# A change to a kernel

A Trainium2 kernel in raw Bass. Each change is traced through the code before it is run; then its result is given, and at the end why.

## The inputs

From the reference program:

~~~python
kernel_name = 'mk_xattn_ffn_d2_seqx_r4_0d88ba'
~~~

The reference program's inputs, by name, type and shape:

~~~text
x: float32 [16, 256, 256]
ctx_1024: float32 [16, 120, 256]
L0_ffn_w_gate: float32 [1024, 256]
L0_ffn_w_up: float32 [1024, 256]
L0_ffn_w_down: float32 [256, 1024]
L1_xattn_Wq1: float32 [256, 512]
L1_xattn_Wk1: float32 [256, 512]
L1_xattn_Wv1: float32 [256, 512]
L1_xattn_Wk2: float32 [256, 512]
L1_xattn_Wv2: float32 [256, 512]
L1_xattn_Wo: float32 [512, 256]
L1_xattn_bo: float32 [256]
L1_ffn_phi_w: float32 [2048, 256]
L1_ffn_phi_b: float32 [2048]
L1_ffn_expert_w: float32 [64, 256, 256]
L1_ffn_expert_b: float32 [64, 256]
~~~

## The kernel

This version passes the check below. Parts that the changes do not touch are left out, as marked.

~~~python
from contextlib import ExitStack
import concourse.bass as bass
from concourse import mybir
ALU = mybir.AluOpType
ACT = mybir.ActivationFunctionType
F32 = mybir.dt.float32
F16 = mybir.dt.float16
BF16 = mybir.dt.bfloat16
AX = mybir.AxisListType
P = 128
B, S, D = 16, 256, 256
T = B * S // P
DC = D // P
I = 120
INNER = 1024
HEADS, DH = 8, 64
HD = HEADS * DH
KEYS = S + I
NE, PS = 64, 32
# ... lines 20 to 25 stand in the diff
LANES = 8
STEPS = I + BLK - 1
UNROLL = 6
class Steps:
    def __init__(self, eng, sem):
        self.eng, self.sem, self.n = eng, sem, 0
    def did(self, ins):
        ins.then_inc(self.sem, 1)
        self.n = self.n + 1
    def seen(self):
        self.eng.wait_ge(self.sem, self.n)
    def then(self, ins):
        self.did(ins)
        self.seen()
    def rounds(self, start, i, each):
        self.n = start + i * each
# ... lines 42 to 52 left out
    own.then(dve.scalar_tensor_tensor(out=var, in0=var, scalar=1.0 / D, in1=tmp, op0=ALU.mult, op1=ALU.add))
# ... lines 54 to 59 left out
def staged(eng, n, *stages, unroll=2):
    deepest = max(lag for lag, _ in stages)
    head = -(-(deepest + unroll) // unroll) * unroll
    def static(j):
        for lag, body in stages:
            b = j - lag
            if 0 <= b < n:
                body(b, b % unroll, b // unroll, b >= unroll)
    for j in range(head):
        static(j)
    with eng.Fori(head // unroll, n // unroll) as i:
        for at in range(unroll):
            for lag, body in stages:
                body(unroll * i + (at - lag), (at - lag) % unroll, i + (at - lag) // unroll, True)
    for j in range(n, n + deepest):
        static(j)
def late(b, least):
    return not isinstance(b, int) or b >= least
def block_width(k):
    return min(BW, S - k * BW)
def program(nc, x, ctx, ctxT, w_gateT, w_upT, w_downT, wq1, wk1, wv1, wk2, wv2, wo, bo, phiT, phi_b,
            expert_w, expert_b, ident_c, lane_start_c, path_end_c, head_sel_c, consts, out, stop):
    cost_d = nc.dram_tensor("cost_d", [B, I, S], F32, kind="Internal").ap()
    path_d = nc.dram_tensor("path_d", [B, I, S], F32, kind="Internal").ap()
    with ExitStack() as top:
        resid = top.enter_context(nc.sbuf_tensor("resid", [P, T, D], F32))
        ident = top.enter_context(nc.sbuf_tensor("ident", [P, P], F32))
        psum = top.enter_context(nc.psum_tensor("psum", [P, 8, 512], F32))
        ps = [psum[:, i, :] for i in range(8)]
        mv = top.enter_context(nc.sbuf_tensor("mv", [P, T, 2], F32))
# ... lines 90 to 100 stand in the diff
        done = top.enter_context(nc.semaphore("out_written"))
        with nc.Block() as block:
            @block.sync
            def _(sp):
                sp.dma_start(out.rearrange("b (h p) d -> p (b h) d", p=P), resid[:]).then_inc(done, 16)
                sp.wait_ge(done, 16)
# ... lines 107 to 113 left out
def rstd_of(own, dve, roots, nth, var, root, rstd, tmp):
    var_ready, root_ready = roots
# ... lines 116 to 118 left out
    own.then(dve.reciprocal(rstd, root))
    own.then(dve.tensor_tensor(tmp, rstd, rstd, ALU.mult))
# ... lines 121 to 127 stand in the diff
        def sem(name):
            return c.enter_context(nc.semaphore(name))
        ones = sb("ones", [P, I])
# ... lines 131 to 133 left out
        xn = sb("xn", [P, 2, 2, D])
        xnT = sb("xnT", [P, 2, DC, S])
# ... lines 136 to 141 stand in the diff
        d2 = sb("d2", [P, 2, S])
        root = sb("root", [P, 2, S])
        dist = sb("dist", [P, 2, S])
        cost = sb("cost", [P, STEPS, BW])
        acc = sb("acc", [P, STEPS + 1, BW + 1])
        row = sb("row", [P, 2, BW + 1])
        least = sb("least", [P, BW])
        pick = sb("pick", [P, STEPS, 2, BW], BF16)
        left = sb("left", [P, STEPS, BW + 1], BF16)
        tie = sb("tie", [P, STEPS, BW], BF16)
        marks = sb("marks", [P, 2, BW + 1])
# ... lines 153 to 160 stand in the diff
        ones_set, cost_set = sem("ones_set"), sem("cost_set")
        xn_ready, xnT_psum, xnT_ready = sem("xn_ready"), sem("xnT_psum"), sem("xnT_ready")
        dots_psum, aa_ready, d2_ready, root_ready, dist_ready = (
            sem("dots_psum"), sem("aa_ready"), sem("d2_ready"), sem("root_ready"), sem("dist_ready"))
        cost_out, cost_in = [sem(f"cost_out{n}") for n in range(2)], sem("cost_in")
        row_ready, row_saved, mark_ready, mark_saved = (
# ... lines 167 to 172 stand in the diff
        def skewed_costs(eng, half):
            eng.wait_ge(cost_set, 1)
            for par in range(2):
                eng.wait_ge(cost_out[par], 16 * B // 2)
            for k in range(half, BLK, 2):
                w = block_width(k)
                eng.dma_start(cost[BLK - 1 - k:P:LANES, k:k + I, 0:w],
                              cost_d[:, :, k * BW:k * BW + w]).then_inc(cost_in, 16)
        def store_paths(eng, half):
            eng.wait_ge(mark_saved, STEPS)
            for k in range(half, BLK, 2):
                w = block_width(k)
                eng.dma_start(path_d[:, :, k * BW:k * BW + w],
                              path[BLK - 1 - k:P:LANES, k:k + I, 0:w]).then_inc(path_out, 16)
        with nc.Block() as block:
            @block.sync
            def _(sp):
                for q in range(4):
                    sp.dma_start(resid[:, 8 * q:8 * q + 8, :],
                                 x.rearrange("b (h p) d -> p (b h) d", p=P)[:, 8 * q:8 * q + 8, :]).then_inc(x_in, 16)
                sp.dma_start(ident[:], ident_c).then_inc(consts_in, 16)
                sp.dma_start(row[:, 0, 0:1], lane_start_c).then_inc(start_in, 16)
                sp.dma_start(inflow[:], path_end_c).then_inc(start_in, 16)
                sp.dma_start(ctx_all[:], ctx.rearrange("b i d -> i b d")).then_inc(ctx_in, 16)
                def load(b, par, r, again):
                    if again:
                        sp.wait_ge(dots_psum, b - 1)
# ... lines 200 to 205 stand in the diff
                    sp.dma_start(masks[:, QB * n:QB * (n + 1), :],
                                 path_d[QB * n:QB * (n + 1)].rearrange("b i s -> i b s")).then_inc(mask_in[n], 16)
            @block.gpsimd
            def _(pool):
                pool.memset(cost[:], BIG).then_inc(cost_set, 1)
                def store(b, par, r, again):
# ... lines 212 to 217 stand in the diff
                pe.wait_ge(ones_set, 1)
                def turn(b, par, r, again):
# ... lines 220 to 225 left out
                def products(b, par, r, again):
                    pe.wait_ge(ctxT_in[par], (r + 1) * 16)
                    pe.wait_ge(xnT_ready, (b + 1) * 2)
                    if again:
                        pe.wait_ge(d2_ready, b - 1)
# ... lines 231 to 248 left out
            def _(act):
                rstd_root(act, roots, 1, mv[:, :, 1], rroot[:])
                def transposed(b, par, r, again):
                    act.wait_ge(xnT_psum, b + 1)
                    act.activation(xnT[:, par].rearrange("p c s -> p (c s)"), xt_ps[par], ACT.Copy).then_inc(xnT_ready, 1)
                    act.activation(xsq[:, par].rearrange("p c s -> p (c s)"), xt_ps[par], ACT.Square).then_inc(xnT_ready, 1)
                def square_root(b, par, r, again):
                    if again:
                        act.wait_ge(dist_ready, b - 1)
                    act.wait_ge(d2_ready, b + 1)
                    act.activation(root[0:I, par, :], d2[0:I, par, :], ACT.Sqrt).then_inc(root_ready, 1)
                staged(act, B, (0, transposed), (1, square_root))
                skewed_costs(act, 1)
                act.wait_ge(row_ready, 1)
                act.activation(acc[:, 0, :], row[:, 0, :], ACT.Copy).then_inc(row_saved, 1)
                with act.Fori(0, STEPS // UNROLL) as i:
                    for n in range(UNROLL):
                        act.wait_ge(row_ready, UNROLL * i + n + 2)
                        act.activation(acc[:, UNROLL * i + n + 1, :], row[:, 1 - n % 2, :], ACT.Copy).then_inc(row_saved, 1)
                with act.Fori(0, STEPS // UNROLL) as i:
                    for n in range(UNROLL):
                        act.wait_ge(mark_ready, UNROLL * i + n + 1)
                        act.activation(path[:, STEPS - 1 - n - UNROLL * i, :], marks[:, n % 2, 1:], ACT.Copy).then_inc(mark_saved, 1)
                store_paths(act, 1)
            @block.vector
            def _(dve):
                own = Steps(dve, dve_steps)
                dve.memset(ones[:], 1.0).then_inc(ones_set, 1)
                dve.wait_ge(x_in, 64)
# ... lines 278 to 283 left out
                def normalise(b, par, r, again):
                    if again:
                        dve.wait_ge(xnT_psum, b - 1)
                    for h in range(2):
                        t = 2 * b + h
                        dve.tensor_scalar(xn[:, par, h, :], resid[:, t, :], mv[:, t, 0:1], rstd[:, bass.ds(t, 1)],
                                          ALU.subtract, ALU.mult).then_inc(xn_ready, 1)
                sums, newton = Steps(dve, sum_steps), Steps(dve, newton_steps)
                dve.wait_ge(ctx_in, 16)
                for b in range(B):
                    if b:
                        dve.wait_ge(aa_ready, b)
                    dve.tensor_tensor_reduce(csq[:], ctx_all[:, b, :], ctx_all[:, b, :], 1.0, 0.0,
                                             ALU.mult, ALU.add, aa[:, b:b + 1]).then_inc(aa_ready, 1)
# ... lines 298 to 303 stand in the diff
                    sums.then(dve.scalar_tensor_tensor(out=s, in0=dot_ps[par][0:I, 0:S], scalar=-2.0, in1=s,
                                                       op0=ALU.mult, op1=ALU.add))
                    dve.tensor_scalar(d2[0:I, par, :], s, 0.0, None, ALU.max).then_inc(d2_ready, 1)
                def distances(b, par, rnd, again):
                    newton.rounds(0, b, 5)
                    d, r, s, y = (d2[0:I, par, :], root[0:I, par, :], scr[0:I, 1, :], scr[0:I, 2, :])
                    dve.wait_ge(d2_ready, b + 1)
# ... lines 311 to 313 left out
                    newton.did(dve.tensor_tensor(s, r, r, ALU.mult))
                    newton.then(dve.tensor_scalar(y, r, 1e-18, 2.0, ALU.max, ALU.mult))
                    newton.did(dve.tensor_tensor(s, d, s, ALU.subtract))
                    newton.then(dve.reciprocal(y, y))
                    newton.then(dve.tensor_tensor(s, s, y, ALU.mult))
# ... lines 319 to 325 stand in the diff
                dve.wait_ge(start_in, 32)
                own.seen()
# ... lines 328 to 348 left out
                dve.wait_ge(row_saved, STEPS + 1)
# ... lines 350 to 380 left out
                def add(b, par, r, again):
                    dve.wait_ge(gathered, b + 1)
                    both = resid[:, bass.ds(2 * b, 2), :].rearrange("p h d -> p (h d)")
                    dve.tensor_tensor(both, both, xt_ps[par], ALU.add).then_inc(resid_ready, 1)
                    hold(dve, resid_ready, b + 1)
# ... lines 386 to 399 stand in the diff
        identb = sb("f_identb", [P, P], BF16)
        wabs = sb("wabs", [P, 3])
# ... lines 402 to 412 left out
        h = sb("f_h", [P, 2, INNER])
        hr = sb("f_hr", [P, 2, INNER])
        hq = sb("f_hq", [P, 2, INNER], BF16)
        hqT = sb("f_hqT", [P, 2, INNER], BF16)
        magic = sb("f_magic", [P, 1])
# ... lines 418 to 424 stand in the diff
        hr_ready, hq_ready, hq_psum, hqT_ready = sem("hr_ready"), sem("hq_ready"), sem("hq_psum"), sem("hqT_ready")
        down_psum, resid_new, magic_set = sem("down_psum"), sem("resid_new"), sem("magic_set")
        a_steps, b_steps = sem("f_a_steps"), sem("f_b_steps")
        gate_ps = psum[:, 0:2, :].rearrange("p a n -> p (a n)")
        up_ps = psum[:, 2:4, :].rearrange("p a n -> p (a n)")
        xq_ps = psum[:, 4, :].bitcast(BF16)
# ... lines 431 to 441 stand in the diff
                    if again:
                        pool.wait_ge(hq_psum, b - 1)
                    pool.wait_ge(hr_ready, b + 1)
                    pool.tensor_tensor(hq[:, par, :], hr[:, par, :], magic[:].to_broadcast([P, INNER]),
                                       ALU.subtract).then_inc(hq_ready, 1)
                pool.memset(magic[:], ROUND).then_inc(magic_set, 1)
                pool.wait_ge(magic_set, 1)
                pairs(pool, T, settle)
            @block.tensor
            def _(pe):
                pe.wait_ge(w_ones, 1)
                pe.wait_ge(setup, 4)
                pe.matmul(psum[:, 7, 0:3], ones[:], wabs[:], start=True, stop=True).then_inc(w_sums, 1)
# ... lines 455 to 486 left out
            def _(act):
                rstd_root(act, roots, 2, mv[:, :, 1], rroot[:])
                def first(b, par, r, again):
                    act.wait_ge(xq_psum, b + 1)
                    act.activation(xqT[:, par, :], xq_ps[:, 0:D], ACT.Copy).then_inc(xqT_ready, 1)
                    act.wait_ge(wide_psum, b + 1)
                    act.activation(silu[:, par, :], gate_ps, ACT.Silu, scale=ad[:, par, 0:1]).then_inc(silu_ready, 1)
                def second(b, par, r, again):
                    act.wait_ge(hq_psum, b + 1)
                    act.activation(hqT[:, par, :], hq_ps, ACT.Copy).then_inc(hqT_ready, 1)
                staged(act, T, (0, first), (1, second))
            @block.vector
            def _(dve):
# ... lines 500 to 507 stand in the diff
                dve.wait_ge(w_sums, 1)
                one.then(dve.tensor_scalar(wmean[:], psum[:, 7, 0:3], 1.0 / (D * INNER), 1e-5, ALU.mult, ALU.max))
                one.then(dve.reciprocal(wscale[:], wmean[:]))
                for n in range(3):
                    one.then(dve.tensor_scalar(w_t[n][:], w_f[n][:], wscale[:, n:n + 1], ROUND, ALU.mult, ALU.add))
# ... lines 513 to 515 left out
                def quantise(b, par, r, again):
# ... lines 517 to 528 left out
                    dve.tensor_scalar(xq[:, par, :], xr[:, par, :], ROUND, 127.0, ALU.subtract, ALU.min).then_inc(xq_ready, 1)
# ... lines 530 to 542 left out
                def add(b, par, r, again):
                    dve.wait_ge(down_psum, b + 1)
                    dve.scalar_tensor_tensor(out=resid[:, b, :], in0=down_ps[par], scalar=hd[:, par, :], in1=resid[:, b, :],
                                             op0=ALU.mult, op1=ALU.add).then_inc(resid_new, 1)
# ... lines 547 to 557 stand in the diff
        def sb(name, shape, dt=F32):
# ... lines 559 to 566 stand in the diff
        sel = sb("sel", [2 * HEADS, HEADS * P], BF16)
        identb = sb("identb", [P, P], BF16)
        rstd, rtmp, rroot = sb("rstd", [P, T]), sb("rtmp", [P, T]), sb("rroot", [P, T])
        xn = sb("xn", [P, 2, 2, D])
        xTh, xTl = sb("xTh", [P, DC, S], F16), sb("xTl", [P, DC, S], F16)
# ... lines 572 to 578 left out
        shiftT = sb("shiftT", [2 * HEADS, 2, S], BF16)
        probs = sb("probs", [P, 2, 2 * KT, S])
# ... lines 581 to 587 stand in the diff
        xn_ready, xt_psum, xTh_ready, xTl_ready = sem("xn_ready"), sem("xt_psum"), sem("xTh_ready"), sem("xTl_ready")
        q_psum, k_psum, v_psum, qh_ready, kh_ready = sem("q_psum"), sem("k_psum"), sem("v_psum"), sem("qh_ready"), sem("kh_ready")
# ... lines 590 to 597 left out
        simA_ps = psum[:, 3:5, 0:KEYS]
        pv_ps = psum[:, 5, 0:4 * VW].rearrange("p (g n) -> p g n", n=VW)
        bank = [psum[:, 6, :], psum[:, 7, :]]
        shift_ps = psum[:, 3, :].bitcast(BF16)[0:2 * HEADS, 0:S]
# ... lines 602 to 609 stand in the diff
                sp.dma_start(sel_f[:], head_sel_c).then_inc(w_in, 16)
                def load(b, par, r, again):
                    if again:
                        sp.wait_ge(cTl_ready, b - 1)
                    sp.dma_start(ctxTb[:, par], ctxT[b].rearrange("(c p) i -> p c i", p=P)).then_inc(ctx_in[par], 16)
# ... lines 615 to 640 stand in the diff
                        pe.wait_ge(bank_free[0], 5 * b)
                    if late(b, 3):
# ... lines 643 to 648 left out
                def product(dst, lhs, rhs, last=True):
                    for k in range(DC):
                        for n, (a, c) in enumerate(((0, 0), (0, 1), (1, 0))):
                            ins = pe.matmul(dst, lhs(a, k), rhs(c, k), start=(k == 0 and n == 0), stop=(k == DC - 1 and n == 2))
# ... lines 653 to 660 stand in the diff
                        pe.wait_ge(bank_free[1], 5 * b)
                    for n in range(2):
# ... lines 663 to 683 left out
                def turn_output(b, par, r, again):
                    pe.wait_ge(o_ready, PAIRS * (b + 1))
                    for g in range(2):
                        pe.wait_ge(bank_free[g], 5 * (min(b + 3, B) if isinstance(b, int) else b + 3))
# ... lines 688 to 715 left out
                def score(b, par, h, j):
                    lane, m = slice(64 * (h % 2), 64 * (h % 2) + 64), h // 2
                    slot = SLOT[h % 2][j]
                    dst = unit_ps[slot // 2][0:rows[j], (slot % 2) * S:(slot % 2 + 1) * S]
# ... lines 720 to 722 left out
                    pe.matmul(dst, kh[lane, par, m, keys], ql[lane, par, m, :], start=False, stop=False)
                    return pe.matmul(dst, kl[lane, par, m, keys], qh[lane, par, m, :], start=False, stop=True)
                def unit_free(b, p, n):
                    if late(UNITS * b + 3 * p + n, 3):
                        pe.wait_ge(exp_ready, UNITS * b + 3 * p + n - 2)
# ... lines 728 to 733 stand in the diff
                        unit_free(b, p, 0)
                        score(b, par, 2 * p, 0)
# ... lines 736 to 772 left out
                    heads += [(1, values(p - 1))] * (p > 0) + [(2, turn_output)] * (p == 1)
                staged(pe, B, (0, turn), (1, shifts), (2, values(PAIRS - 1)), (0, project), *heads)
# ... lines 775 to 780 stand in the diff
                    act.wait_ge(ctx_in[par], 16 * (r + 1))
                    act.activation(cTh[:, par], ctxTb[:, par], ACT.Copy).then_inc(cTh_ready, 1)
                    act.wait_ge(xt_psum, b + 1)
                    act.activation(xTh[:].rearrange("p c s -> p (c s)"), bank[0], ACT.Copy).then_inc(xTh_ready, 1)
                def projected(b, par, r, again):
                    for n in range(2):
                        act.wait_ge(q_psum, 2 * b + n + 1)
                        act.activation(qh[:, par, 2 * n:2 * n + 2, :].rearrange("p m s -> p (m s)"), bank[1 - n],
                                       ACT.Copy, scale=1.0 / WS).then_inc(qh_ready, 1)
                    for m in range(HEADS // 2):
                        act.wait_ge(k_psum, 4 * b + m + 1)
                        act.activation(kh[:, par, m, :], bank[1 - m % 2][:, 0:KEYS], ACT.Copy, scale=1.0 / WS).then_inc(kh_ready, 1)
                    if late(b, 2):
                        act.wait_ge(pv_psum, PAIRS * (b - 1))
                    for j in range(KT):
                        act.wait_ge(v_psum, KT * b + j + 1)
                        act.activation(v[0:rows[j], par, j, :, 0:DH],
                                       bank[1 - j % 2][0:rows[j], :].rearrange("p (h d) -> p h d", d=DH),
                                       ACT.Copy, scale=1.0 / WS).then_inc(bank_free[1 - j % 2], 1)
                def turned_output(b, par, r, again):
                    for n in range(2):
                        act.wait_ge(oT_psum, 2 * b + n + 1)
                        act.activation(oT[:, 2 * n:2 * n + 2, :].rearrange("p m s -> p (m s)"), bank[n], ACT.Copy).then_inc(oT_ready, 1)
# ... lines 804 to 813 left out
                def shifted(b, par, r, again):
                    act.wait_ge(shift_psum, b + 1)
                    act.activation(shiftT[:, par, :], shift_ps, ACT.Copy).then_inc(shiftT_ready, 1)
                exps = [(1, exponentials(p)) for p in range(PAIRS)]
                staged(act, B, (0, turned), (1, shifted), (0, projected), *exps[:2], (2, turned_output), *exps[2:])
            @block.vector
            def _(dve):
                own = Steps(dve, own_steps)
                dve.memset(v[:, :, :, :, DH:VW], 1.0).then_inc(setup, 1)
# ... lines 823 to 830 stand in the diff
                    for h in range(2):
                        dve.tensor_scalar(xn[:, par, h, :], resid[:, 2 * b + h, :], mv[:, 2 * b + h, 0:1],
                                          rstd[:, bass.ds(2 * b + h, 1)], ALU.subtract, ALU.mult).then_inc(xn_ready, 1)
                def less(out, psum_of, high):
                    return dve.scalar_tensor_tensor(out=out, in0=psum_of, scalar=1.0 / WS, in1=high, op0=ALU.mult, op1=ALU.subtract)
                def low_x(b, par, r, again):
                    dve.wait_ge(xTh_ready, b + 1)
                    flat = [x[:].rearrange("p c s -> p (c s)") for x in (xTh, xTl)]
                    dve.tensor_tensor(flat[1], bank[0], flat[0], ALU.subtract).then_inc(xTl_ready, 1)
# ... lines 840 to 854 left out
                def split(b, par, r, again):
# ... lines 856 to 860 left out
                    dve.scalar_tensor_tensor(out=shift[:, par, :, HEADS:], in0=top[:, par], scalar=-1.0,
                                             in1=shift[:, par, :, 0:HEADS], op0=ALU.mult, op1=ALU.subtract).then_inc(shift_ready, 1)
                def normal(p):
                    def body(b, par, r, again):
# ... lines 865 to 869 left out
                        for u in range(2):
                            ins = dve.tensor_tensor(o[:, par, :, (2 * p + u) * DH:(2 * p + u + 1) * DH],
# ... lines 872 to 888 left out
def moe(nc, psum, resid, mv, stats, ident, roots, phiT, phi_b, expert_w, expert_b, consts, out):
    PHI = 64.0
    Q = 4
    QS = SLOTS // Q
    QE = NE // Q
    ST = SLOTS // P
# ... lines 895 to 897 left out
    GW = GT * P
    with ExitStack() as outer:
        def sb(name, shape, dt=F32):
            return outer.enter_context(nc.sbuf_tensor("m_" + name, shape, dt))
        def sem(name):
            return outer.enter_context(nc.semaphore("m_" + name))
# ... lines 904 to 922 left out
        LT = 3
# ... lines 924 to 928 left out
        with nc.Block() as block:
            @block.sync
            def _(sp):
                sp.dma_start(selC_f[:], consts["selC"]).then_inc(c_in, 16)
                sp.dma_start(sel_sum[:], consts["sel_sum"]).then_inc(c_in, 16)
                rows = out.rearrange("b (h p) d -> p (b h) d", p=P)
                def store(b, par, r, again):
                    sp.wait_ge(y_added, 2 * b + 2)
                    sp.dma_start(rows[:, bass.ds(GT * b, GT), :], resid[:, bass.ds(GT * b, GT), :]).then_inc(stored, 16)
                pairs(sp, G, store)
                sp.wait_ge(stored, 16 * G)
            @block.tensor
            def _(pe):
                pe.wait_ge(c_in, 32)
                pe.wait_ge(selC_ready, 1)
                def logits(s):
                    def body(b, par, r, again):
                        if late(ST * b + s, LT):
                            pe.wait_ge(ex_ready, ST * b + s - LT + (2 if par == 0 and s < 2 else 1))
                        dst, slots, toks = lt_ps[(ST * par + s) % LT], slice(s * P, (s + 1) * P), bass.ds(GW * b, GW)
# ... lines 949 to 952 left out
                        pe.matmul(dst, selC[:], shiftC[:, toks], start=False, stop=True).then_inc(lt_psum, 1)
# ... lines 954 to 978 left out
            def _(act):
                def exponential(s):
                    def body(b, par, r, again):
                        act.wait_ge(lt_psum, ST * b + s + 1)
                        if late(b, 2):
                            act.wait_ge(cl_ready, ST * (b - 2) + s + 1)
                        act.activation(e[:, par, s, :], lt_ps[(ST * par + s) % LT], ACT.Exp, bias=phib_col[:, s:s + 1],
                                       scale=1.0 / PHI).then_inc(ex_ready, 1)
                    return body
                def high(s):
                    def body(b, par, r, again):
                        act.wait_ge(norm_ready, ST * b + s + 1)
                        if late(ST * b + s, 4):
                            act.wait_ge(y_step, ST * b + s - 3)
                        act.activation(ch[:, s % 4, :], e[:, par, s, :], ACT.Copy).then_inc(ch_ready, 1)
                    return body
                steps = []
                for s in range(ST):
                    steps += [behind(3, s, high), (0, exponential(s))]
                staged(act, G, *steps)
            @block.gpsimd
            def _(pool):
                def low(s):
                    def body(b, par, r, again):
                        pool.wait_ge(ch_ready, ST * b + s + 1)
                        pool.tensor_tensor(cl[:, s % 4, :], e[:, par, s, :], ch[:, s % 4, :], ALU.subtract).then_inc(cl_ready, 1)
                    return body
                staged(pool, G, *[(0, low(s)) for s in range(ST)])
            @block.vector
            def _(dve):
                dve.wait_ge(c_in, 32)
                dve.tensor_copy(selC[:], selC_f[:]).then_inc(selC_ready, 1)
                def accumulate(s):
                    def body(b, par, r, again):
# ... lines 1013 to 1020 left out
                        ins = dve.tensor_tensor(total[:, s % 2, :], before, e[:, par, s, :], ALU.add)
                        ins.then_inc(tot_ready, 2 if s == 1 else 1)
                    return body
                def normalise(s):
# ... lines 1025 to 1041 left out
def gather_slots(nc, psum, resid, mv, stats, ident, roots, phiT, phi_b, expert_w, expert_b, consts,
                 xTh, xTl, ph, pl, shiftC, phib_col, yh, yl, PHI, Q, QS, QE, ST, EP):
    with ExitStack() as c:
        def sb(name, shape, dt=F32):
            return c.enter_context(nc.sbuf_tensor("g_" + name, shape, dt))
        def sem(name):
            return c.enter_context(nc.semaphore("g_" + name))
        slots_in = sb("slots_in", [P, DC, SLOTS])
        cmax = sb("cmax", [P, T, Q, PS])
        with ExitStack() as c1:
            def sb1(name, shape, dt=F32):
                return c1.enter_context(nc.sbuf_tensor("g_" + name, shape, dt))
# ... lines 1054 to 1071 left out
            w_in, parts_in, setup = sem("w_in"), sem("parts_in"), sem("setup")
# ... lines 1073 to 1085 left out
            with nc.Block() as block:
                @block.sync
                def _(sp):
                    sp.dma_start(phi_f[:], phiT.rearrange("(c p) n -> p c n", p=P)).then_inc(w_in, 16)
                    sp.dma_start(pb_row, phi_b).then_inc(w_in, 16)
                    sp.dma_start(selD_f[:], consts["selD"]).then_inc(w_in, 16)
                    sp.dma_start(phib_col[:], consts["phi_b_col"]).then_inc(w_in, 16)
                    sp.wait_ge(parts_ready, 3)
                    for n in range(3):
                        sp.dma_start(pb3[n:n + 1, :], pb_parts[n]).then_inc(parts_in, 16)
                @block.tensor
                def _(pe):
# ... lines 1098 to 1106 left out
                    pe.wait_ge(setup, 3)
                    pe.wait_ge(phi_ready, 2)
                    pe.wait_ge(parts_in, 48)
                    with pe.Fori(0, Q) as q:
                        def logits(t, slot, r, again):
# ... lines 1112 to 1114 left out
                            dst, toks, cols = log_ps[slot], bass.ds(t * P, P), bass.ds(q * QS, QS)
# ... lines 1116 to 1119 left out
                            pe.matmul(dst, ones3[:], pb3[:, cols], start=False, stop=True).then_inc(log_psum, 1)
# ... lines 1121 to 1126 left out
                        def gather(t, slot, r, again):
# ... lines 1128 to 1132 left out
                            for k in range(DC):
                                high = xh[:, t, k * P:(k + 1) * P]
# ... lines 1135 to 1145 left out
                def _(act):
                    rstd_root(act, roots, 4, mv[:, :, 1], rroot[:])
                    def highs(b, par, r, again):
                        hold(act, xn_ready, b + 1)
                        act.activation(xh[:, b, :], xn[:, par, :], ACT.Copy).then_inc(xh_ready, 1)
                        hold(act, x_psum, b + 1)
                        act.activation(xTh[:, :, bass.ds(b * P, P)], x_ps[par].rearrange("p (c t) -> p c t", c=DC),
                                       ACT.Copy).then_inc(xTh_ready, 1)
                    pairs(act, T, highs)
                    with act.Fori(0, Q) as q:
                        def take_tops(t, slot, r, again):
                            act.wait_ge(spT_psum, T * q + t + 1)
                            act.activation(spT[:, slot % 2, :], spT_ps[0:2 * QE, 0:P], ACT.Copy).then_inc(spT_ready, 1)
# ... lines 1159 to 1164 left out
                        def high(t, slot, r, again):
# ... lines 1166 to 1169 left out
                            act.activation(dh[:, slot, :], e[:, slot, :], ACT.Copy).then_inc(dh_ready, 1)
                        staged(act, T, (0, take_tops), (0, exponential), (1, high), unroll=4)
                @block.gpsimd
                def _(pool):
                    with pool.Fori(0, Q) as q:
                        def product(t, slot, r, again):
                            u = T * q + t
                            pool.wait_ge(einv_ready, u + 1)
                            pool.tensor_tensor(e[:, slot, :].rearrange("p (n s) -> p n s", s=PS),
                                               e[:, slot, :].rearrange("p (n s) -> p n s", s=PS),
                                               einv[:, slot % 2, :].unsqueeze(2).to_broadcast([P, QE, PS]),
                                               ALU.mult).then_inc(dn_ready, 1)
                        def low(t, slot, r, again):
                            pool.wait_ge(dh_ready, T * q + t + 1)
                            pool.tensor_tensor(dl[:, slot, :], e[:, slot, :], dh[:, slot, :], ALU.subtract).then_inc(dl_ready, 1)
                        staged(pool, T, (0, product), (1, low), unroll=4)
                @block.vector
                def _(dve):
                    own = Steps(dve, own_steps)
                    dve.sem_inc(slot_taken, 1)
                    dve.memset(ones3[:], 1.0).then_inc(setup, 1)
                    dve.tensor_copy(identb[:], ident[:]).then_inc(setup, 1)
                    moments(own, dve, stats, mv, rtmp[:])
                    rstd_of(own, dve, roots, 4, mv[:, :, 1], rroot[:], rstd[:], rtmp[:])
                    def parts(b, par, r, again):
# ... lines 1195 to 1198 left out
                        dve.tensor_scalar(xn[:, par, :], resid[:, b, :], mv[:, b, 0:1], rstd[:, bass.ds(b, 1)],
                                          ALU.subtract, ALU.mult).then_inc(xn_ready, 1)
# ... lines 1201 to 1252 left out
def experts(nc, psum, ident, roots, slots_in, cmax, expert_w, expert_b, consts, shiftC, yh, yl, Q, ST, EP):
    RING = 4
    with ExitStack() as c:
        def sb(name, shape, dt=F32):
            return c.enter_context(nc.sbuf_tensor("x_" + name, shape, dt))
        def sem(name):
            return c.enter_context(nc.semaphore("x_" + name))
# ... lines 1260 to 1274 left out
        w_in = [sem(f"w_in{n}") for n in range(RING)]
        b_in, setup, own_steps = sem("b_in"), sem("setup"), sem("own_steps")
# ... lines 1277 to 1281 left out
        with nc.Block() as block:
            @block.sync
            def _(sp):
                sp.dma_start(esel[:], consts["esel"]).then_inc(b_in, 16)
                def load(s, slot, r, again):
                    if late(s, RING):
                        sp.wait_ge(y_psum, s - RING + 1)
                    sp.dma_start(bias[:, slot, :], expert_b[bass.ds(EP * s, EP), :]).then_inc(w_in[slot], 16)
                    for j in range(EP):
                        sp.dma_start(w[:, slot, j], expert_w[EP * s + j].rearrange("(c p) n -> p c n", p=P)).then_inc(w_in[slot], 16)
                staged(sp, ST, (0, load), unroll=RING)
            @block.tensor
            def _(pe):
# ... lines 1295 to 1331 left out
            def _(act):
# ... lines 1333 to 1362 left out
            def _(dve):
# ... lines 1364 to 1378 left out
                def normalise(s, par, r, again):
# ... lines 1380 to 1389 left out
def kernel(**inputs):
# ... lines 1391 to 1398 left out
    arrays = {
# ... lines 1400 to 1408 left out
        "head_sel_c": np.kron(np.tile(np.eye(HEADS, dtype=f32), (2, 1)), np.ones((1, P), f32)),
# ... lines 1410 to 1427 left out
~~~

## The check

Each version is built for the chip and then run in the instruction-level simulator with its race detector on. The run must end, and the outputs must be finite and agree with the reference within bounds. A version can fail by a data race, a semaphore race, a deadlock, NaN or inf, wrong values, a read of memory that it has not written, or a refusal by the build. The simulator fills memory that was never written with NaN and refuses most reads of bytes that still belong to an earlier tile. The race detector takes semaphore waits and drains, with what follows from them, as order. Queue order serves between TensorE's matmuls and transposes, except in the row-tile case below; on another engine it does not order a compute instruction's write after an earlier compute instruction's read, whatever the distance. It also counts as data races, when nothing orders them, two engines on one PSUM bank and 32-partition quadrant, reads included; two matmuls from different row tiles of one tiling mode into one bank and quadrant; and two Pool instructions in which different Q7 cores both read or both write the same 16 partitions, the cores being counted from each operand's start partition. A wait on an engine's compute instruction covers its earlier compute instructions. Most reads of SBUF or PSUM bytes last written under another tensor's name are refused, padding included.

## Change 1, to the kernel above

~~~diff
--- before.py
+++ after.py
@@ -20,6 +20,7 @@
 SLOTS = NE * PS
 LN_EPS = 1e-5
 BIG = 1e30
+WS = 64.0
 ROUND = 12582912.0
 BLK = 7
 BW = 37
@@ -90,11 +91,18 @@
         stats = top.enter_context(nc.sbuf_tensor("stats", [P, T, 6], F32))
         x_in = top.enter_context(nc.semaphore("x_in"))
         roots = [top.enter_context(nc.semaphore(name)) for name in ("var_ready", "std_ready")]
-        align(nc, ps, resid, mv, stats, ident, roots, x_in, x, ctx, ctxT, ident_c, lane_start_c, path_end_c, cost_d, path_d)
-        if stop != 1:
-            ffn(nc, psum, resid, mv, stats, ident, roots, w_gateT, w_upT, w_downT)
-        if stop not in (1, 2):
-            attention(nc, psum, resid, mv, stats, ident, roots, ctxT, wq1, wk1, wv1, wk2, wv2, wo, bo, head_sel_c)
+        with ExitStack() as for_attention:
+            w_parts = [[for_attention.enter_context(nc.sbuf_tensor(f"w_{n}_{part}", [P, DC, HD], F16)) for part in "hl"]
+                       for n in range(5)]
+            with ExitStack() as for_ffn:
+                w_f = [for_ffn.enter_context(nc.sbuf_tensor(f"w{n}_f", [P, DC * INNER], F32)) for n in range(3)]
+                w_in = for_ffn.enter_context(nc.semaphore("ffn_w_in"))
+                align(nc, ps, resid, mv, stats, ident, roots, x_in, x, ctx, ctxT, ident_c, lane_start_c, path_end_c,
+                      cost_d, path_d, (w_gateT, w_upT, w_downT), w_f, w_in, (wq1, wk1, wv1, wk2, wv2), w_parts)
+                if stop != 1:
+                    ffn(nc, psum, resid, mv, stats, ident, roots, w_f, w_in)
+            if stop not in (1, 2):
+                attention(nc, psum, resid, mv, stats, ident, roots, ctxT, w_parts, wo, bo, head_sel_c)
         if stop == 0:
             moe(nc, psum, resid, mv, stats, ident, roots, phiT, phi_b, expert_w, expert_b, consts, out)
             return
@@ -121,7 +129,8 @@
     own.then(dve.tensor_tensor(tmp, tmp, var, ALU.mult))
     own.then(dve.tensor_scalar(tmp, tmp, -0.5, 1.5, ALU.mult, ALU.add))
     own.then(dve.tensor_tensor(rstd, rstd, tmp, ALU.mult))
-def align(nc, ps, resid, mv, stats, ident, roots, x_in, x, ctx, ctxT, ident_c, lane_start_c, path_end_c, cost_d, path_d):
+def align(nc, ps, resid, mv, stats, ident, roots, x_in, x, ctx, ctxT, ident_c, lane_start_c, path_end_c, cost_d, path_d,
+          ffn_w, w_f, w_in, attention_w, w_parts):
     with ExitStack() as c:
         def sb(name, shape, dt=F32):
             return c.enter_context(nc.sbuf_tensor(name, shape, dt))
@@ -136,6 +145,7 @@
         xsq = sb("xsq", [P, 2, DC, S])
         ctx_all = sb("ctx_all", [I, B, D])
         ctxTb = sb("ctxTb", [P, 2, DC, I])
+        w_stage = sb("w_stage", [P, DC, HD])
         csq = sb("csq", [I, D])
         scr = sb("scr", [P, 3, S])
         aa = sb("aa", [I, B])
@@ -153,8 +163,8 @@
         flow = sb("flow", [P, 2, BW + 2])
         inflow = sb("inflow", [P, BW + 1])
         edge = sb("edge", [P, 1])
-        path = sb("path", [P, STEPS, BW])
-        masks = sb("masks", [I, B, S])
+        path = cost
+        masks = acc[0:I].rearrange("p s w -> p (s w)")[:, 0:B * S].rearrange("p (b s) -> p b s", s=S)
         QB = B // 4
         consts_in, start_in, ctx_in = sem("consts_in"), sem("start_in"), sem("ctx_in")
         ctxT_in = [sem(f"ctxT_in{n}") for n in range(2)]
@@ -167,6 +177,7 @@
             sem("row_ready"), sem("row_saved"), sem("mark_ready"), sem("mark_saved"))
         path_out, mask_in, gathered, resid_ready = (
             sem("path_out"), [sem(f"mask_in{n}") for n in range(4)], sem("gathered"), sem("resid_ready"))
+        stage_in, stage_steps = sem("stage_in"), sem("stage_steps")
         dve_steps, sum_steps, newton_steps = sem("dve_steps"), sem("sum_steps"), sem("newton_steps")
         xt_ps = [ps[0], ps[1]]
         dot_ps = [ps[2], ps[3]]
@@ -200,6 +211,9 @@
                     sp.dma_start(ctxTb[:, par], ctxT[b].rearrange("(c p) i -> p c i", p=P)).then_inc(ctxT_in[par], 16)
                 pairs(sp, B, load)
                 skewed_costs(sp, 0)
+                for f, src in zip(w_f, ffn_w):
+                    rows = src.shape[0] // P
+                    sp.dma_start(f[:].rearrange("p (c n) -> p c n", c=rows), src.rearrange("(c p) n -> p c n", p=P)).then_inc(w_in, 16)
                 store_paths(sp, 0)
                 sp.wait_ge(path_out, 16 * BLK)
                 for n in range(4):
@@ -212,6 +226,15 @@
                     pool.wait_ge(dist_ready, b + 1)
                     pool.dma_start(cost_d[b], dist[0:I, par, :]).then_inc(cost_out[par], 16)
                 pairs(pool, B, store)
+                own = Steps(pool, stage_steps)
+                for n, (src, (high, low)) in enumerate(zip(attention_w, w_parts)):
+                    if n:
+                        own.seen()
+                    pool.dma_start(w_stage[:], src.rearrange("(c p) n -> p c n", p=P)).then_inc(stage_in, 16)
+                    pool.wait_ge(stage_in, 16 * (n + 1))
+                    own.then(pool.tensor_scalar(w_stage[:], w_stage[:], WS, None, ALU.mult))
+                    own.then(pool.tensor_copy(high[:], w_stage[:]))
+                    own.did(pool.tensor_tensor(low[:], w_stage[:], high[:], ALU.subtract))
             @block.tensor
             def _(pe):
                 pe.wait_ge(consts_in, 16)
@@ -298,6 +321,8 @@
                 dve.wait_ge(aa_ready, B)
                 def squares(b, par, rnd, again):
                     sums.rounds(0, b, 2)
+                    if late(b, 1):
+                        dve.wait_ge(d2_ready, b)
                     dve.wait_ge(dots_psum, b + 1)
                     s = scr[0:I, 0, :]
                     sums.then(dve.tensor_scalar(s, dot_ps[par][0:I, S:2 * S], aa[:, bass.ds(b, 1)], None, ALU.add))
@@ -319,7 +344,7 @@
                     if again:
                         dve.wait_ge(cost_out[par], 16 * rnd)
                     dve.tensor_tensor(dist[0:I, par, :], r, s, ALU.add).then_inc(dist_ready, 1)
-                staged(dve, B, (0, normalise), (1, squares), (2, distances))
+                staged(dve, B, (0, normalise), (2, squares), (3, distances))
                 own.n = start
                 own.did(dve.memset(row[:, 0, 1:], BIG))
                 own.did(dve.memset(row[:, 1, :], BIG))
@@ -386,14 +411,13 @@
                     for h in range(2):
                         dve.bn_stats(stats[:, 2 * b + h, :], resid[:, 2 * b + h, :])
                 pairs(dve, B, add)
-def ffn(nc, psum, resid, mv, stats, ident, roots, w_gateT, w_upT, w_downT):
+def ffn(nc, psum, resid, mv, stats, ident, roots, w_f, w_in):
     KC = INNER // P
     with ExitStack() as c:
         def sb(name, shape, dt=F32):
             return c.enter_context(nc.sbuf_tensor(name, shape, dt))
         def sem(name):
             return c.enter_context(nc.semaphore(name))
-        w_f = [sb(f"w{n}_f", [P, DC * INNER]) for n in range(3)]
         w_t = [sb(f"w{n}_t", [P, DC * INNER]) for n in range(3)]
         w_q = [sb(f"w{n}_q", [P, DC * INNER], BF16) for n in range(3)]
         ones = sb("f_ones", [P, P])
@@ -418,7 +442,6 @@
         hmax = sb("f_hmax", [P, 2, 1])
         hs = sb("f_hs", [P, 2, 1])
         hd = sb("f_hd", [P, 2, 1])
-        w_in = [sem(f"w_in{n}") for n in range(3)]
         setup, w_ones, w_sums, w_ready = sem("f_setup"), sem("w_ones"), sem("w_sums"), sem("w_ready")
         xq_ready, xq_psum, xqT_ready = sem("xq_ready"), sem("xq_psum"), sem("xqT_ready")
         wide_psum, silu_ready, h_ready = sem("wide_psum"), sem("silu_ready"), sem("h_ready")
@@ -431,11 +454,6 @@
         hq_ps = psum[:, 5, :].bitcast(BF16)
         down_ps = [psum[:, 6, 0:D], psum[:, 7, 0:D]]
         with nc.Block() as block:
-            @block.sync
-            def _(sp):
-                sp.dma_start(w_f[0][:].rearrange("p (c n) -> p c n", c=DC), w_gateT.rearrange("(c p) n -> p c n", p=P)).then_inc(w_in[0], 16)
-                sp.dma_start(w_f[1][:].rearrange("p (c n) -> p c n", c=DC), w_upT.rearrange("(c p) n -> p c n", p=P)).then_inc(w_in[1], 16)
-                sp.dma_start(w_f[2][:].rearrange("p (c n) -> p c n", c=KC), w_downT.rearrange("(c p) n -> p c n", p=P)).then_inc(w_in[2], 16)
             @block.gpsimd
             def _(pool):
                 def settle(b, par, r, again):
@@ -500,8 +518,8 @@
                 one, two = Steps(dve, a_steps), Steps(dve, b_steps)
                 dve.memset(ones[:], 1.0).then_inc(w_ones, 1)
                 dve.tensor_copy(identb[:], ident[:]).then_inc(setup, 1)
+                dve.wait_ge(w_in, 48)
                 for n in range(3):
-                    dve.wait_ge(w_in[n], 16)
                     dve.tensor_reduce(wabs[:, n:n + 1], w_f[n][:], AX.X, ALU.add, apply_absolute_value=True).then_inc(setup, 1)
                 moments(one, dve, stats, mv, rtmp[:])
                 rstd_of(one, dve, roots, 2, mv[:, :, 1], rroot[:], rstd[:], rtmp[:])
@@ -547,11 +565,10 @@
                     hold(dve, resid_new, b + 1)
                     dve.bn_stats(stats[:, b, :], resid[:, b, :])
                 staged(dve, T, (0, quantise), (1, product), (2, add))
-def attention(nc, psum, resid, mv, stats, ident, roots, ctxT, wq1, wk1, wv1, wk2, wv2, wo, bo, head_sel_c):
+def attention(nc, psum, resid, mv, stats, ident, roots, ctxT, w_parts, wo, bo, head_sel_c):
     VW = DH + 1
     PAIRS = HEADS // 2
     UNITS = 3 * PAIRS
-    WS = 64.0
     KT = DC + 1
     rows = [P, P, I]
     with ExitStack() as c:
@@ -559,8 +576,6 @@
             return c.enter_context(nc.sbuf_tensor("t_" + name, shape, dt))
         def sem(name):
             return c.enter_context(nc.semaphore("t_" + name))
-        w_f = [sb(f"w_f{n}", [P, DC, HD]) for n in range(5)]
-        w_parts = [[sb(f"w_{n}_{part}", [P, DC, HD], F16) for part in "hl"] for n in range(5)]
         wo_sb = sb("wo", [P, HD // P, D])
         bo_sb = sb("bo", [P, 2, D])
         sel_f = sb("sel_f", [2 * HEADS, HEADS * P])
@@ -581,7 +596,7 @@
         rsum = sb("rsum", [P, 2, 4])
         o = sb("o", [P, 2, 2, HD])
         oT = sb("oT", [P, HD // P, S])
-        w_in, setup, weights_ready = sem("w_in"), sem("setup"), sem("weights_ready")
+        w_in, setup = sem("w_in"), sem("setup")
         ctx_in = [sem(f"ctx_in{n}") for n in range(2)]
         cTh_ready, cTl_ready, biased = sem("cTh_ready"), sem("cTl_ready"), sem("biased")
         own_steps = sem("own_steps")
@@ -602,8 +617,6 @@
         with nc.Block() as block:
             @block.sync
             def _(sp):
-                for dst, src in zip(w_f, (wq1, wk1, wv1, wk2, wv2)):
-                    sp.dma_start(dst[:], src.rearrange("(c p) n -> p c n", p=P)).then_inc(w_in, 16)
                 sp.dma_start(wo_sb[:], wo.rearrange("(c p) n -> p c n", p=P)).then_inc(w_in, 16)
                 for h in range(2):
                     sp.dma_start(bo_sb[:, h, :], bo).then_inc(w_in, 16)
@@ -615,26 +628,20 @@
                 pairs(sp, B, load)
             @block.gpsimd
             def _(pool):
-                pool.wait_ge(w_in, 16 * 9)
-                for f, (high, low) in zip(w_f, w_parts):
-                    pool.tensor_scalar(high[:], f[:], WS, None, ALU.mult).then_inc(weights_ready, 1)
-                for n, (f, (high, low)) in enumerate(zip(w_f, w_parts)):
-                    pool.tensor_scalar(f[:], f[:], WS, None, ALU.mult).then_inc(weights_ready, 1)
-                for n, (f, (high, low)) in enumerate(zip(w_f, w_parts)):
-                    pool.wait_ge(weights_ready, 6 + n)
-                    pool.tensor_tensor(low[:], f[:], high[:], ALU.subtract).then_inc(weights_ready, 1)
                 def split_context(b, par, r, again):
                     if again:
                         pool.wait_ge(v_psum, KT * (b - 1))
                     pool.wait_ge(cTh_ready, b + 1)
                     pool.tensor_tensor(cTl[:, par], ctxTb[:, par], cTh[:, par], ALU.subtract).then_inc(cTl_ready, 1)
+                    if not late(b, 1):
+                        pool.wait_ge(w_in, 16 * 4)
                     pool.wait_ge(xn_ready, 2 * b + 2)
                     pool.tensor_tensor(resid[:, bass.ds(2 * b, 2), :], resid[:, bass.ds(2 * b, 2), :], bo_sb[:],
                                        ALU.add).then_inc(biased, 1)
                 pairs(pool, B, split_context)
             @block.tensor
             def _(pe):
-                pe.wait_ge(setup, 3)
+                pe.wait_ge(setup, 2)
                 def turn(b, par, r, again):
                     pe.wait_ge(xn_ready, 2 * b + 2)
                     if late(b, 1):
@@ -653,8 +660,6 @@
                     return ins
                 def project(b, par, r, again):
                     xT, cT = (xTh, xTl), (cTh, cTl)
-                    if not late(b, 1):
-                        pe.wait_ge(weights_ready, 15)
                     pe.wait_ge(xTh_ready, b + 1)
                     pe.wait_ge(xTl_ready, b + 1)
                     if late(b, 1):
@@ -728,6 +733,8 @@
                 def scores_first(p):
                     def body(b, par, r, again):
                         if p == 0:
+                            if not late(b, 1):
+                                pe.wait_ge(setup, 3)
                             pe.wait_ge(bank_free[0], 5 * b + 5)
                             pe.wait_ge(bank_free[1], 5 * b + 5)
                             pe.wait_ge(shiftT_ready, b + 1)
@@ -775,6 +782,8 @@
             @block.scalar
             def _(act):
                 rstd_root(act, roots, 3, mv[:, :, 1], rroot[:])
+                act.wait_ge(w_in, 16 * 4)
+                act.activation(sel[:], sel_f[:], ACT.Copy).then_inc(setup, 1)
                 def turned(b, par, r, again):
                     if again:
                         act.wait_ge(v_psum, KT * (b - 1))
@@ -823,8 +832,6 @@
                 dve.tensor_copy(identb[:], ident[:]).then_inc(setup, 1)
                 moments(own, dve, stats, mv, rtmp[:])
                 rstd_of(own, dve, roots, 3, mv[:, :, 1], rroot[:], rstd[:], rtmp[:])
-                dve.wait_ge(w_in, 16 * 9)
-                dve.tensor_copy(sel[:], sel_f[:]).then_inc(setup, 1)
                 def normalise(b, par, r, again):
                     if again:
                         dve.wait_ge(xt_psum, b - 1)
~~~

### Trace

1. The diff in order.
   - `WS` becomes a module constant.
   - `program`: `w_parts` (ten F16 tensors), `w_f` (three F32 tensors) and `ffn_w_in` are allocated in outer stacks.
   - `align`: adds `w_stage`, `stage_in` and `stage_steps`; `path` becomes `cost`, `masks` a view of `acc`.
   - SP in `align`: three `w_f` loads before `store_paths`.
   - Pool in `align`: five staging rounds.
   - DVE in `align`: a `d2_ready` wait, and stage lags 0,1,2 become 0,2,3.
   - `ffn`: its SP block goes, and DVE waits for `w_in` 48.
   - `attention`: weight splitting and `weights_ready` go; `w_in` counts become 64; the `sel` copy moves to ACT; PE waits `setup` 2, later 3.

2. Space in `align`, bytes per partition.
   - Outer: resid 32768, ident 512, mv and stats 1024, w_parts 10*2048 = 20480, w_f 3*8192 = 24576.
   - Inner: w_stage 4096, cost 126*37*4 = 18648, acc 127*38*4 = 19304, ctx_all 16384, xn/xnT/xsq 12288, ctxTb 1920, csq 1024, scr 3072, d2/root/dist 6144, pick 18648, left 9576, tie 9324, small ones about 2000.
   - That is about 202 thousand, against about 208 KiB. The few unprinted tensors are not in the sum. In `ffn` growth is 20 KiB, and its printed tensors stay far below. `attention` loses 20 KiB of F32 weights.

3. `path = cost`. Can ACT overwrite a cost that DVE still needs? ACT writes `path[:, STEPS - 1 - n - UNROLL * i, :]` after `mark_ready` 1, 2, up to 126. Marks come from the DVE backtrace, behind the forward pass and `dve.wait_ge(row_saved, STEPS + 1)`; waiting on a mark covers earlier DVE instructions. Forward reads of `cost` are therefore done. The backtrace lines are left out, but nothing printed there names `cost`. Steps 125 down to 0 are all written at width 37, so every cell stored was written under the name `cost`. The first store waits for `mark_saved` 126.

4. `masks` over `acc`. The view takes 4096 of 127*38 = 4826 elements on 120 partitions, in bounds. SP writes it after `path_out` 112, hence after all marks; ACT's acc writes and DVE's reads made before the marks precede that. The mask reader has its `mask_in` waits as before, and the tensor name is still `acc`.

5. SP loads. Gate and up have 256 rows, so `rows` is 2 and n is 1024; down has 1024 rows, so `rows` is 8 and n is 256. Each fills 2048 elements. All three raise one semaphore, but the only wait is `dve.wait_ge(w_in, 48)`, the complete total, so partial completions cannot pass it. The semaphore and destination outlive `align`. The removed SP block held nothing but these loads.

6. Pool staging.
   - n=0: the DMA fills `w_stage`, the wait takes 16, scale is step 1, the high copy is step 2 and low is step 3 without a wait.
   - n=1: `own.seen()` waits 3 before the next DMA overwrites `w_stage`; data is awaited at 32. n=4 waits 12, then 80.
   - Each read after write has its wait, and only one staging DMA is in flight.
   - All operands are SBUF and start at partition 0, so each core stays on its own partitions. The arithmetic is the former one: F16 of 64w, then 64w minus that.

7. DVE stages. With deepest 3 and unroll 2, head is 6; the loop covers j=6..15 and the tail j=16..18.
   - At j=2 comes squares(0); at j=3 squares(1) waits `d2_ready` 1, then distances(0). At j=18 comes distances(15).
   - At i=3, at=0: squares b=4, par 0, r=2; distances b=3, par 1, r=1. Both are right.
   - squares(b) runs at step b+2; distances(b-2) ran at b+1, waited for its root and, after its own read of d2, for its `newton.then` steps, so ACT's read and its own are complete.
   - `scr` row 0: the new wait `d2_ready` >= b covers squares(b-1), its last reader.

8. Does the longer lag close a cycle?
   - normalise(j) needs turn(j-2), whose inputs came two trips earlier.
   - squares(j-2) needs products(j-2), which needs `d2_ready` j-3, given at DVE step j-2, and transposed(j-2).
   - ACT runs transposed(j-2) before square_root(j-3), and square_root(j-3) needs squares(j-3), given at DVE step j-1.
   - distances(j-3) then finds that root coming. ACT's `dist_ready` wait for b needs distances(b-2), at DVE step b+1, before squares(b).
   - The next transposed is held only by square_root, which DVE can satisfy. No cycle results; PE's turn lines are omitted.

9. Attention `w_in`: wo, two bo and sel_f give 4*16 = 64. Pool waits 64 at b=0 before reading `bo_sb`. ACT waits 64 before copying `sel_f`. PE has no direct wait for `wo_sb`; its `setup` 3 follows ACT's wait and precedes the lag-2 output work.

10. `setup` now has two producers: DVE gives two, ACT one. Can PE's wait for 2 pass on the v memset plus ACT's copy, before `identb`? ACT first runs `rstd_root(act, roots, 3, ...)`, the counterpart of `rstd_of`, which unpacks `var_ready, root_ready`. DVE calls `rstd_of` after both setup instructions and `moments`. The helper's wait is among omitted lines, but ACT needs DVE's variance there. ACT's increment therefore follows both DVE increments: 1 and 2 are always DVE's, and 3 is ACT's.

11. Who orders `sel` for PE? Body `scores_first(p)` waits 3 when p is 0 and b is the static 0, before its `score` call. `identb` for the shift transpose is under the wait for 2. Projection uses neither.

12. PE reads `w_parts` without `weights_ready`. The last `low` is only counted, but the Pool block of `align` and all of `ffn` end before `attention`. The existing kernel crosses blocks this way too: `stats` is written by DVE's `bn_stats` in `ffn` and read by DVE's `moments` in `attention`, with no wait of its own between. The Trainium skill does not say what a block end orders. Pool waited for its staging DMAs itself, so only compute crosses the border; the tensors keep their names and storage.

13. Weighing: no certain fault appears. The riskiest new access is PE's early `setup` wait for 2 with ACT as a third incrementer, closed by `rstd_root(act, roots, 3, ...)` ahead of ACT's copy; next come the unguarded `w_parts` reads, closed by the block ends. The forecast is a pass, with residual risk in omitted lines.

Verdict before the run: it passes the check (chance of passing: 82 in 100).

### Result

The version passed the check.

## Why change 1 passed

A near version failed with a data race:

~~~text
RaceCondition: Single-core race (core 0)
WRITE(scr) without proper synchronization with prior op READ(scr) which is DVE instruction #87, but this WRITE is only synchronized with DVE instructions through #86.
Prior Instruction I-668 : DVE TensorScalarPtr wait:S[sum_steps]>=2 out=[dt.float32@d2_set:[[512, 120], [1, 256]]] in=[dt.float32@scr_set:[[768, 120], [1, 256]], 0] op0=AluOpType.max reverse0=False op1=AluOpType.bypass reverse1=False apply_transpose=False is_tensor_scalar_addr=False is_scalar_tensor_tensor=False is_tensor_tensor_scan=False negate_second_output=False  update:S[d2_ready]++1
[cut]
~~~

From that version to this one:

~~~diff
--- before.py
+++ after.py
@@ -322,4 +322,6 @@
                 def squares(b, par, rnd, again):
                     sums.rounds(0, b, 2)
+                    if late(b, 1):
+                        dve.wait_ge(d2_ready, b)
                     dve.wait_ge(dots_psum, b + 1)
                     s = scr[0:I, 0, :]
~~~

The easiest place to break is row 0 of `scr`. Each `squares` trip ends by reading it into `d2`, and the next trip overwrites it. The message pairs that read, waiting `sum_steps` >= 2, so in `squares(0)`, with a later write ordered only through DVE instruction #86; the read is #87. The rule is in the check's text: outside TensorE, queue order does not order a compute instruction's write after an earlier compute instruction's read.

Moving `squares` from lag 1 to lag 2 opens the gap. At trip 3 `squares(1)` runs before the first `distances`. From trip 4 on, the previous trip's `newton.then` waits lie between two `squares` and cover the older read. The added `dve.wait_ge(d2_ready, b)` is 1 for `squares(1)`, exactly the increment of the instruction in the message.

In the passing kernel the cover was likely indirect. `squares(1)` waited `dots_psum` 2. If PE turns batch 2 before the products of batch 1, that implies `normalise(2)` finished, and under lag 1 it stands after `squares(0)`. Under lag 2 it stands before. PE's stage list is left out, so this part is inferred. The new wait cannot block: its increment comes from an earlier DVE instruction.

On a chip. No chip run of this version is shown, and a pass in the simulator leaves that open.

The trace in hindsight. The forecast was right. Step 7 decided it: it matched `d2_ready` >= b to the last reader of `scr` row 0. It did not ask why the wait became necessary with the new lags, and step 13 ranked other accesses as riskier.

Step 8 is false in "The next transposed is held only by square_root": `transposed` also has `act.wait_ge(xnT_psum, b + 1)`, so PE's turn holds it too.

The pass settles, for the simulator, the doubts over the unprinted PE turns, the helper's wait before ACT's third `setup` increment, the unguarded `w_parts` reads across blocks and the unsummed tensors. Steps 2, 3, 8, 10 and 12 leaned on left-out lines or unstated block-end order.

To carry over. When the lag of a software-pipelined stage changes, recheck each scratch row reused by the next trip, above all in the first trips before a later stage's waits begin: an indirect wait may have covered the old read only because of the old stage order.
